# A change to a kernel

A Trainium2 kernel in Tile for eight cores. Each change is traced through the code before it is run; then its result is given, and at the end why.

## The inputs

From the reference program:

~~~python
kernel_name = 'mk_prb_d1_jaxref_r8_ab3586'
~~~

The reference program's inputs, by name, type and shape, before any split over the cores:

~~~text
L0_attn_input_seq_embs: bfloat16 [1, 2048, 256]
L0_attn_Wq: bfloat16 [256, 256]
L0_attn_Wk: bfloat16 [256, 256]
L0_attn_Wv: bfloat16 [256, 256]
L0_ffn_w_ln1: bfloat16 [256]
L0_ffn_wq: bfloat16 [256, 256]
L0_ffn_bq: bfloat16 [256]
L0_ffn_wk: bfloat16 [256, 256]
L0_ffn_bk: bfloat16 [256]
L0_ffn_wv: bfloat16 [256, 256]
L0_ffn_bv: bfloat16 [256]
L0_ffn_wo: bfloat16 [256, 256]
L0_ffn_w_ln2: bfloat16 [256]
L0_ffn_w_router: bfloat16 [256, 8]
L0_ffn_w_gate_e: bfloat16 [8, 256, 176]
L0_ffn_w_up_e: bfloat16 [8, 256, 176]
L0_ffn_w_down_e: bfloat16 [8, 176, 256]
L0_ffn_w_sh_gate: bfloat16 [256, 704]
L0_ffn_w_sh_up: bfloat16 [256, 704]
L0_ffn_w_sh_down: bfloat16 [704, 256]
L0_ffn_w_sh_eg: bfloat16 [256, 1]
~~~

## The kernel

This version passes the check below. Lines that stand in the diff are not repeated here, as marked.

~~~python
# ... lines 1 to 8 stand in the diff
I32 = mybir.dt.int32
A = mybir.AluOpType
# ... lines 11 to 39 stand in the diff
            if h < 15 - dp:
                mA[dp, h] = -30000.0
    cm = np.where(np.arange(128)[None, :] <= np.arange(128)[:, None], 0.0, -30000.0)
# ... lines 43 to 55 stand in the diff
    out = outs[0]
    I = {k.replace("L0_ffn_", "").replace("L0_attn_", "a_"): v[tuple([slice(None)] * len(v.shape))] for k, v in ins.items()}
# ... lines 58 to 111 stand in the diff
        sel9 = t_([9, 17 * 128], FH, "sel9")
        SP.dma_start(out=sel9[:], in_=C["sel9"][:, :])
        wg = t_([128, 2, 2112], BF, "wg")
        wu = t_([128, 2, 2112], BF, "wu")
        for w, ne, nsh in ((wg, "w_gate_e", "w_sh_gate"), (wu, "w_up_e", "w_sh_up")):
            for kt in range(2):
                SP.dma_start(out=w[:, kt, 0:1408].rearrange("p (e i) -> p e i", e=8),
                             in_=I[ne][:, 128 * kt:128 * kt + 128, :].rearrange("e p i -> p e i"))
            SP.dma_start(out=w[:, :, 1408:2112], in_=I[nsh].rearrange("(t p) i -> p t i", p=128))
        wd = t_([128, 17, 256], BF, "wd")
# ... lines 122 to 230 stand in the diff
            pmt = psm()
# ... lines 232 to 379 stand in the diff
            V.tensor_scalar(nl1[:], t8[:, 0:1], -1.0, None, A.mult)
# ... lines 381 to 423 stand in the diff
~~~

## The check

Each version is built for the chip and then run in the instruction-level simulator with its race detector on. The run must end, and the outputs must be finite and agree with the reference within bounds. A version can fail by a data race, a semaphore race, a deadlock, NaN or inf, wrong values, a read of memory that it has not written, or a refusal by the build. The simulator fills memory that was never written with NaN and refuses most reads of bytes that still belong to an earlier tile. Tile gives a tile its slot at its first write; tiles of one tag take their slots in the order in which the code first writes them, while other ready work may be reordered; a deadlock over slots is found when the kernel is built.

## Change 1, to the kernel above

~~~diff
--- before.py
+++ after.py
@@ -1,8 +1,9 @@
+import contextlib
 import numpy as np
 import ml_dtypes
 import concourse.bass as bass
+from concourse.kernels.custom_comms.mesh import tile_mesh_allgather_device
 from concourse import mybir
-from concourse.kernels.custom_comms.mesh import tile_mesh_allgather_device
 F32 = mybir.dt.float32
 BF = mybir.dt.bfloat16
 FH = mybir.dt.float16
@@ -11,29 +12,16 @@
 ACT = mybir.ActivationFunctionType
 AX = mybir.AxisListType
 RG = [list(range(8))]
-SHIFT = 30.0
+SHIFT = 73.0
 def input_shard_spec():
-    c8 = ("core_a", "core_b", "hbm")
-    return {
-        "L0_ffn_wq": (None, c8), "L0_ffn_wk": (None, c8), "L0_ffn_wv": (None, c8),
-        "L0_ffn_bq": (c8,), "L0_ffn_bk": (c8,), "L0_ffn_bv": (c8,),
-    }
+    return {}
 def _consts():
-    bf = ml_dtypes.bfloat16
     inv = 1.0 / 1000000.0 ** (np.arange(0, 16, 2, dtype=np.float64) / 16)
-    ang = np.arange(2048, dtype=np.float64)[None, :] * inv[:, None]
-    ang = np.concatenate([ang, ang], 0)
+    ang = np.arange(2048, dtype=np.float64)[:, None] * inv[None, :]
+    ang = np.concatenate([ang, ang], 1)
     cos, sin = np.cos(ang), np.sin(ang)
-    sgn = np.where(np.arange(16) < 8, -1.0, 1.0)[:, None]
-    grp = np.concatenate([cos, sin * sgn], 0)
-    tab = np.concatenate([grp * 0.25, grp * 0.25, grp, grp], 0)
-    selq = np.zeros((128, 128)); selk = np.zeros((128, 128))
-    for g in range(4):
-        h = g % 2
-        for d in range(16):
-            for cs in range(2):
-                selq[h * 32 + cs * 16 + d, 32 * g + 1 + d] = 1
-                selk[64 + h * 32 + cs * 16 + d, 32 * g + 1 + d] = 1
+    sgn = np.where(np.arange(16) < 8, -1.0, 1.0)[None, :]
+    rt = np.concatenate([cos * 0.25, sin * sgn * 0.25, cos, sin * sgn], 1)
     mA = np.zeros((16, 16))
     for dp in range(16):
         for h in range(16):
@@ -43,13 +31,10 @@
     sel9 = np.zeros((9, 17 * 128))
     for c in range(2112):
         sel9[min(c // 176, 8), c] = 1
-    onek = np.zeros((128, 1)); onek[::32] = 1
     return dict(
-        tab=tab.astype(np.float16),
-        ch=np.concatenate([np.eye(128), selq, selk, cm], 1).astype(np.float16),
-        cb=np.concatenate([np.eye(128), np.tile(mA.reshape(1, 256), (128, 1))], 1).astype(bf),
+        rt=rt.astype(np.float16),
+        ch=np.concatenate([np.eye(128), cm, np.tile(mA.reshape(1, 256), (128, 1))], 1).astype(np.float16),
         sel9=sel9.astype(np.float16),
-        onek=onek.astype(np.float32),
     )
 def kernel(tc, ins, outs):
     nc = tc.nc
@@ -58,54 +43,46 @@
     x = I["a_input_seq_embs"]
     C = {k: nc.inline_tensor(v, name="cst_" + k) for k, v in _consts().items()}
     V, S, G, T, SP = nc.vector, nc.scalar, nc.gpsimd, nc.tensor, nc.sync
-    import contextlib
     with contextlib.ExitStack() as st:
         sb = st.enter_context(tc.sbuf_pool(name="sb", bufs=1))
         wk = st.enter_context(tc.sbuf_pool(name="wk", bufs=2))
-        pp = st.enter_context(tc.sbuf_pool(name="pp", bufs=4))
-        ps_s = st.enter_context(tc.psum_pool(name="ps_s", bufs=2))
+        pp = st.enter_context(tc.sbuf_pool(name="pp", bufs=6))
+        ps_s = st.enter_context(tc.psum_pool(name="ps_s", bufs=3))
         ps_a = st.enter_context(tc.psum_pool(name="ps_a", bufs=1))
-        ps_m = st.enter_context(tc.psum_pool(name="ps_m", bufs=3))
+        ps_m = st.enter_context(tc.psum_pool(name="ps_m", bufs=1))
         def t_(shape, dt, name, pool=sb, **k):
             return pool.tile(shape, dt, name=name, **k)
         def psm(dt=F32, n=512):
             return ps_m.tile([128, n], dt, name="m", tag="m")
+        def pss(dt=F32, n=512):
+            return ps_s.tile([128, 2, n], dt, name="s", tag="s")
+        avb = ps_a.tile([128, 512], F32, name="avb")
+        av = avb[:, 0:256]
         pid = SP.partition_id()
-        xall = t_([128, 16, 256], BF, "xall")
-        xv = x[0].rearrange("(j p) c -> p j c", p=128)
-        SP.dma_start(out=xall[:, 0:4, :], in_=xv[:, 0:4, :])
+        xo = t_([128, 2, 256], BF, "xo")
+        rt = t_([128, 2, 64], FH, "rt")
+        xv = x[0].rearrange("(t n) c -> n t c", t=2)
+        SP.dma_start(out=xo[:], in_=xv[bass.ds(pid * 128, 128)])
+        rv = C["rt"][:, :].rearrange("(t n) c -> n t c", t=2)
+        SP.dma_start(out=rt[:], in_=rv[bass.ds(pid * 128, 128)])
         ch = t_([128, 512], FH, "ch")
         S.dma_start(out=ch[:], in_=C["ch"][:, :])
-        identh, selq, selk, cmask = (ch[:, 128 * i:128 * i + 128] for i in range(4))
-        wst = t_([128, 2, 3, 32], BF, "wst")
+        identh, cmask, maskA = ch[:, 0:128], ch[:, 128:256], ch[:, 256:512]
+        wst = t_([128, 2, 768], BF, "wst")
         for i, n in enumerate(["wq", "wk", "wv"]):
-            S.dma_start(out=wst[:, :, i, :], in_=I[n].rearrange("(t p) c -> p t c", p=128))
+            S.dma_start(out=wst[:, :, 256 * i:256 * i + 256], in_=I[n].rearrange("(t p) c -> p t c", p=128))
         wln1 = t_([128, 2], BF, "wln1")
         S.dma_start(out=wln1[:], in_=I["w_ln1"].rearrange("(t p) -> p t", p=128))
-        wln2 = t_([128, 2], BF, "wln2")
-        brow = t_([1, 96], BF, "brow")
+        bia = t_([128, 768], BF, "bia")
         for i, n in enumerate(["bq", "bk", "bv"]):
-            S.dma_start(out=brow[:, 32 * i:32 * i + 32], in_=I[n].unsqueeze(0))
-        onek = t_([128, 1], F32, "onek")
-        S.dma_start(out=onek[:], in_=C["onek"][:, :])
-        tab = t_([128, 2048], FH, "tab")
-        SP.dma_start(out=tab[:, 0:512], in_=C["tab"][:, 0:512])
-        for c in range(1, 4):
-            SP.dma_start(out=xall[:, 4 * c:4 * c + 4, :], in_=xv[:, 4 * c:4 * c + 4, :])
-        SP.dma_start(out=tab[:, 512:2048], in_=C["tab"][:, 512:2048])
-        xo = t_([128, 2, 256], BF, "xo")
-        for c in range(4):
-            SP.dma_start(out=xo[(c % 2) * 64:(c % 2) * 64 + 64, c // 2, :],
-                         in_=x[0, bass.ds(pid * 64 + 512 * c, 64), :])
-        cb = t_([128, 384], BF, "cb")
-        SP.dma_start(out=cb[:], in_=C["cb"][:, :])
-        identb, maskA = cb[:, 0:128], cb[:, 128:384]
+            SP.dma_start(out=bia[:, 256 * i:256 * i + 256], in_=I[n].unsqueeze(0).to_broadcast([128, 256]))
         wA = t_([128, 3, 2, 256], BF, "wA")
         for i, n in enumerate(["a_Wq", "a_Wk", "a_Wv"]):
             SP.dma_start(out=wA[:, i, :, :], in_=I[n].rearrange("(t p) c -> p t c", p=128))
+        wo = t_([128, 2, 256], BF, "wo")
+        SP.dma_start(out=wo[:], in_=I["wo"].rearrange("(s p) c -> p s c", p=128))
+        wln2 = t_([128, 2], BF, "wln2")
         SP.dma_start(out=wln2[:], in_=I["w_ln2"].rearrange("(t p) -> p t", p=128))
-        wo = t_([32, 8, 256], BF, "wo")
-        SP.dma_start(out=wo[:], in_=I["wo"].rearrange("(s p) c -> p s c", p=32))
         wr = t_([128, 2, 9], BF, "wr")
         SP.dma_start(out=wr[:, :, 0:8], in_=I["w_router"].rearrange("(t p) e -> p t e", p=128))
         SP.dma_start(out=wr[:, :, 8:9], in_=I["w_sh_eg"].rearrange("(t p) e -> p t e", p=128))
@@ -122,109 +99,121 @@
         SP.dma_start(out=wd[:, 0:11, :], in_=I["w_down_e"].rearrange("e i h -> (e i) h").rearrange("(t p) h -> p t h", p=128))
         SP.dma_start(out=wd[:, 11:16, :], in_=I["w_sh_down"][0:640, :].rearrange("(t p) h -> p t h", p=128))
         SP.dma_start(out=wd[0:64, 16, :], in_=I["w_sh_down"][640:704, :])
-        vext = t_([128, 16, 2, 64], BF, "vext")
-        G.memset(vext[:], 1.0)
+        qa = [t_([128, 1024], FH, f"qa{t}") for t in range(2)]
+        ka = [t_([128, 1024], FH, f"ka{t}") for t in range(2)]
+        qf = [t_([128, 1024], FH, f"qf{t}") for t in range(2)]
+        vext = [t_([128, 8, 64], BF, f"vext{t}") for t in range(2)]
+        vsend = [t_([128, 8, 2, 32], BF, f"vsend{t}") for t in range(2)]
+        for t in range(2):
+            G.memset(qa[t][:], 0.0)
+            G.memset(ka[t][:], 0.0)
+            for g in range(4):
+                G.memset(ka[t][32 * g:32 * g + 1, :], 1.0)
+            G.memset(vsend[t][:, :, :, 16:32], 0.0)
+            G.memset(vsend[t][:, :, :, 16:17], 1.0)
         mt = t_([128, 16, 4, 32], FH, "mt")
         G.memset(mt[:], 0.0)
-        kpad = t_([128, 2, 272], BF, "kpad")
-        vpad = t_([128, 2, 272], BF, "vpad")
+        kpad = t_([128, 2, 272], FH, "kpad")
+        vpad = t_([128, 2, 272], FH, "vpad")
         G.memset(kpad[:], 0.0)
         G.memset(vpad[:], 0.0)
-        ones1 = t_([1, 128], BF, "ones1")
-        G.memset(ones1[:], 1.0)
-        w1 = t_([128, 2, 128], FH, "w1")
-        wv = t_([128, 2, 32], FH, "wv")
-        w1f = t_([128, 2], F32, "w1f")
-        V.tensor_copy(w1f[:], wln1[:])
-        for kt in range(2):
-            d = w1[:, kt, :].rearrange("p (q s e) -> p q s e", q=4, s=2)
-            s_ = wst[:, kt, 0:2, :].rearrange("p a b -> p (a b)").rearrange("p (q e) -> p q e", q=4)
-            sc = w1f[:, kt:kt + 1]
-            G.tensor_scalar(d[:, :, 0, :], s_, sc, None, A.mult)
-            G.tensor_scalar(d[:, :, 1, 0:8], s_[:, :, 8:16], sc, None, A.mult)
-            G.tensor_scalar(d[:, :, 1, 8:16], s_[:, :, 0:8], sc, None, A.mult)
-            G.tensor_scalar(wv[:, kt, :], wst[:, kt, 2, :], sc, None, A.mult)
-        b1 = t_([1, 128], BF, "b1")
-        bd = b1[:].rearrange("o (q s e) -> o q s e", q=4, s=2)
-        bs = brow[:, 0:64].rearrange("o (q e) -> o q e", q=4)
-        G.tensor_copy(bd[:, :, 0, :], bs)
-        G.tensor_copy(bd[:, :, 1, 0:8], bs[:, :, 8:16])
-        G.tensor_copy(bd[:, :, 1, 8:16], bs[:, :, 0:8])
-        bps = psm()
-        T.matmul(bps[:, 0:1], lhsT=b1[:], rhs=ones1[:, 0:1], start=True, stop=True)
-        T.matmul(bps[:, 32:64], lhsT=ones1[:], rhs=brow[:, 64:96], start=True, stop=True)
-        bqk = t_([128, 1], F32, "bqk")
-        bv = t_([128, 32], F32, "bv")
-        V.tensor_copy(bqk[:], bps[:, 0:1])
-        V.tensor_copy(bv[:], bps[:, 32:64])
         def rsqrt(y, v, shape, pool):
             i = pool.tile(shape, I32, name="rsi", tag="rsi")
             V.tensor_scalar(i[:], v.bitcast(I32), 1, None, A.logical_shift_right)
             V.tensor_scalar(y.bitcast(I32), i[:], -1.0, 1597463007.0, A.mult, A.add)
             a = pool.tile(shape, F32, name="rsa", tag="rsa")
-            for _ in range(3):
+            for _ in range(2):
                 V.tensor_tensor(out=a[:], in0=v, in1=y, op=A.mult)
                 V.scalar_tensor_tensor(out=a[:], in0=a[:], scalar=-0.5, in1=y, op0=A.mult, op1=A.mult)
                 V.scalar_tensor_tensor(out=y, in0=a[:], scalar=1.5, in1=y, op0=A.add, op1=A.mult)
-        def stats(src, n, pre):
-            s6 = wk.tile([128, n, 6], F32, name="s6" + pre)
-            mv = wk.tile([128, n, 2], F32, name="mv" + pre)
-            for j in range(n):
-                V.bn_stats(s6[:, j, :], src[:, j, :])
-                V.bn_aggr(mv[:, j, :], s6[:, j, :])
-            return mv
-        hT = t_([128, 2, 2048], FH, "hT")
-        qa = t_([128, 2048], FH, "qa")
-        qf = t_([128, 2048], FH, "qf")
-        ka = t_([128, 2048], FH, "ka")
-        def qkv(c):
-            sl = slice(512 * c, 512 * c + 512)
-            mv = stats(xall[:, 4 * c:4 * c + 4, :], 4, "")
-            vs = wk.tile([128, 4], F32, name="vs")
-            V.tensor_scalar(vs[:], mv[:, :, 1], 1.0 + 1e-6, 1e-11, A.mult, A.add)
-            r = wk.tile([128, 4], F32, name="r")
-            rsqrt(r[:], vs[:], [128, 4], wk)
-            h16 = wk.tile([128, 4, 256], FH, name="h16")
-            for j in range(4):
-                e = V if c == 0 else G
-                e.tensor_scalar(h16[:, j, :], xall[:, 4 * c + j, :], mv[:, j, 0:1], r[:, j:j + 1], A.subtract, A.mult)
-            pt = psm(FH, 1024)
-            ptv = pt[:].rearrange("p (k t) -> p k t", k=2)
-            for j in range(4):
-                for kt in range(2):
-                    T.transpose(ptv[:, kt, 128 * j:128 * j + 128], h16[:, j, 128 * kt:128 * kt + 128], identh)
-            V.tensor_copy(hT[:, :, sl], ptv)
-            pq = psm()
-            for kt in range(2):
-                T.matmul(pq[:], lhsT=w1[:, kt, :], rhs=hT[:, kt, sl], start=kt == 0, stop=kt == 1)
-            pv = psm()
-            for j in range(4):
-                for kt in range(2):
-                    T.matmul(pv[:, 32 * j:32 * j + 32], lhsT=hT[:, kt, 512 * c + 128 * j:512 * c + 128 * j + 128],
-                             rhs=wv[:, kt, :], start=kt == 0, stop=kt == 1)
-            u = wk.tile([128, 512], FH, name="u")
-            V.scalar_tensor_tensor(out=u[:], in0=pq[:], scalar=bqk[:], in1=tab[:, sl], op0=A.add, op1=A.mult)
-            pk = psm()
-            T.matmul(pk[:], lhsT=selk, rhs=u[:], start=True, stop=True)
-            V.tensor_scalar(ka[:, sl], pk[:], onek[:], None, A.add)
-            pqa = psm()
-            T.matmul(pqa[:], lhsT=selq, rhs=u[:], start=True, stop=True)
-            V.tensor_copy(qa[:, sl], pqa[:])
-            for dup in range(2):
-                V.tensor_tensor(out=vext[:, 4 * c:4 * c + 4, :, 16 * dup:16 * dup + 16],
-                                in0=pv[:, 0:128].rearrange("p (j h e) -> p j h e", j=4, h=2),
-                                in1=bv[:].rearrange("p (h e) -> p h e", h=2).unsqueeze(1).to_broadcast([128, 4, 2, 16]), op=A.add)
-            mx = ps_s.tile([128, 2, 512], F32, name="s", tag="s")
-            for j in range(4):
-                for h in range(2):
-                    first = c == 0 and j == 0
-                    if first:
-                        T.matmul(mx[:, h, 0:128], lhsT=identh, rhs=cmask, start=True, stop=False)
-                    T.matmul(mx[:, h, 128 * j:128 * j + 128],
-                             lhsT=qa[32 * h:32 * h + 32, 512 * c + 128 * j:512 * c + 128 * j + 128],
-                             rhs=ka[32 * h:32 * h + 32, 0:128], start=not first, stop=True, tile_position=(32 * h, 0))
+        s6 = t_([128, 2, 6], F32, "s6")
+        mv = t_([128, 2, 2], F32, "mv")
+        xc = t_([128, 2, 256], FH, "xc")
+        for t in range(2):
+            V.bn_stats(s6[:, t, :], xo[:, t, :])
+            V.bn_aggr(mv[:, t, :], s6[:, t, :])
+            V.tensor_scalar(xc[:, t, :], xo[:, t, :], mv[:, t, 0:1], None, A.subtract)
+        vs = t_([128, 2, 2], F32, "vs")
+        V.tensor_scalar(vs[:, 0, :], mv[:, :, 1], 1.0 + 1e-6, 1e-11, A.mult, A.add)
+        V.tensor_scalar(vs[:, 1, :], mv[:, :, 1], 1e-5, None, A.add)
+        sd = t_([128, 2, 2], F32, "sd")
+        S.activation(sd[:], vs[:], ACT.Sqrt)
+        rr = t_([128, 2, 2], F32, "rr")
+        V.reciprocal(rr[:], sd[:])
+        w1f = t_([128, 2], F32, "w1f")
+        G.tensor_copy(w1f[:], wln1[:])
+        w2f = t_([128, 2], F32, "w2f")
+        G.tensor_copy(w2f[:], wln2[:])
+        hT = t_([128, 2, 2, 128], FH, "hT")
+        for t in range(2):
+            pt = pss(FH, 1024)
+            for kt in range(2):
+                T.transpose(pt[:, kt, 0:128], xc[:, t, 128 * kt:128 * kt + 128], identh)
+            V.tensor_scalar(hT[:, t, 0, :], pt[:, 0, 0:128], w1f[:, 0:1], None, A.mult)
+            S.activation(hT[:, t, 1, :], pt[:, 1, 0:128], ACT.Copy, scale=w1f[:, 1:2])
+            pj = pss()
+            for kt in range(2):
+                T.matmul(pj[:, 0, :], lhsT=hT[:, t, kt, :], rhs=wst[:, kt, 0:512], start=kt == 0, stop=kt == 1)
+            for kt in range(2):
+                T.matmul(pj[:, 1, 0:256], lhsT=hT[:, t, kt, :], rhs=wst[:, kt, 512:768], start=kt == 0, stop=kt == 1)
+            qk = wk.tile([128, 2, 16, 16], FH, name="qk")
+            V.scalar_tensor_tensor(out=qk[:].rearrange("p x h d -> p (x h d)"), in0=pj[:, 0, :], scalar=rr[:, 0, t:t + 1],
+                                   in1=bia[:, 0:512], op0=A.mult, op1=A.add)
+            rtv = rt[:, t, :].rearrange("p (x s e) -> p x s e", x=2, s=2)
+            t1 = wk.tile([128, 2, 16, 16], FH, name="t1")
+            t2 = wk.tile([128, 2, 16, 16], FH, name="t2")
+            V.tensor_tensor(out=t1[:], in0=qk[:], in1=rtv[:, :, 0, :].unsqueeze(2).to_broadcast([128, 2, 16, 16]), op=A.mult)
+            for hf in range(2):
+                V.tensor_tensor(out=t2[:, :, :, 8 * hf:8 * hf + 8], in0=qk[:, :, :, 8 - 8 * hf:16 - 8 * hf],
+                                in1=rtv[:, :, 1, 8 * hf:8 * hf + 8].unsqueeze(2).to_broadcast([128, 2, 16, 8]), op=A.mult)
+            qkp = wk.tile([128, 2, 2, 8, 16], FH, name="qkp")
+            for x_ in range(2):
+                V.tensor_tensor(out=qkp[:, x_].rearrange("p e s d -> p s e d"),
+                                in0=t1[:, x_].rearrange("p (s e) d -> p s e d", e=2),
+                                in1=t2[:, x_].rearrange("p (s e) d -> p s e d", e=2), op=A.add)
+            pq = psm(FH, 1024)
+            for i in range(4):
+                T.transpose(pq[:, 128 * i:128 * i + 128], qkp[:, i // 2, i % 2].rearrange("p s d -> p (s d)"), identh)
+            qkT = t_([128, 4, 128], FH, f"qkT{t}")
+            S.activation(qkT[:].rearrange("p i n -> p (i n)"), pq[:, 0:512], ACT.Copy)
+            V.scalar_tensor_tensor(out=vsend[t][:, :, :, 0:16], in0=pj[:, 1, 0:256].rearrange("p (s h d) -> p s h d", s=8, h=2),
+                                   scalar=rr[:, 0, t:t + 1],
+                                   in1=bia[:, 512:768].rearrange("p (s h d) -> p s h d", s=8, h=2), op0=A.mult, op1=A.add)
+            with tc.collective(replica_groups=RG, shared_outs=[qa[t][:], ka[t][:], vext[t][:]], sems=2) as cc:
+                s1, s2 = cc.sems
+                n = 0
+                for i in range(4):
+                    dst = (qa, ka)[i // 2][t]
+                    for dup in range(2):
+                        g = 32 * (i % 2 + 2 * dup) + 1
+                        n += cc.remote_dma_broadcast_einops(dst[g:g + 16, :].rearrange("d (r n) -> d r n", r=8), qkT[:, i, :],
+                                                            remote_sem=s1, rearrange="R (S d) n -> S d R n")
+                n2 = cc.remote_dma_broadcast_einops(vext[t][:], vsend[t][:].rearrange("p s h f -> p s (h f)"),
+                                                    remote_sem=s2, rearrange="R p S f -> S p R f")
+                cc.wait_inc(s1, n, acquire=[qa[t][:], ka[t][:]])
+                cc.wait_inc(s2, n2, acquire=[vext[t][:]])
+        def prep(c):
+            t, lc = c // 2, 512 * (c % 2)
             m8 = wk.tile([128, 2, 4], F32, name="m8")
-            V.tensor_reduce(m8[:], mx[:].rearrange("p h (j k) -> p h j k", j=4), axis=AX.X, op=A.max, negate=True)
+            if c == 0:
+                for j in range(4):
+                    mx = pss()
+                    for h in range(2):
+                        q_ = qa[0][32 * h:32 * h + 32, 128 * j:128 * j + 128]
+                        T.matmul(mx[:, h, 128 * j:128 * j + 128], lhsT=identh, rhs=cmask, start=True, stop=False)
+                        T.matmul(mx[:, h, 128 * j:128 * j + 128], lhsT=q_, rhs=ka[0][32 * h:32 * h + 32, 128 * j:128 * j + 128],
+                                 start=False, stop=True, tile_position=(32 * h, 0))
+                        if j:
+                            T.matmul(mx[:, h, 0:128 * j], lhsT=q_, rhs=ka[0][32 * h:32 * h + 32, 0:128 * j],
+                                     start=True, stop=True, tile_position=(32 * h, 0))
+                    V.tensor_reduce(m8[:, :, j], mx[:, :, 0:128 * j + 128], axis=AX.X, op=A.max, negate=True)
+            else:
+                mx = pss()
+                for j in range(4):
+                    for h in range(2):
+                        T.matmul(mx[:, h, 128 * j:128 * j + 128], lhsT=qa[t][32 * h:32 * h + 32, lc + 128 * j:lc + 128 * j + 128],
+                                 rhs=ka[0][32 * h:32 * h + 32, 0:128], start=True, stop=True, tile_position=(32 * h, 0))
+                V.tensor_reduce(m8[:], mx[:].rearrange("p h (j k) -> p h j k", j=4), axis=AX.X, op=A.max, negate=True)
             for dup in range(2):
                 V.tensor_scalar(mt[:, 4 * c:4 * c + 4, 2 * dup:2 * dup + 2, 0].rearrange("p j h -> p h j"),
                                 m8[:], -SHIFT, None, A.add)
@@ -232,148 +221,176 @@
             for j in range(4):
                 T.matmul(pmt[:, 128 * j:128 * j + 128], lhsT=mt[:, 4 * c + j, :, :].rearrange("p g e -> p (g e)"),
                          rhs=identh, start=True, stop=True)
-            V.tensor_tensor(out=qf[:, sl], in0=pmt[:], in1=qa[:, sl], op=A.add)
-        ctx = t_([128, 4, 512], FH, "ctx")
-        def attn(c):
-            av = ps_a.tile([128, 512], F32, name="av", tag="av")
-            nkb = 4 * c + 4
-            for kb in range(nkb):
-                w0 = max(0, kb - 4 * c) * 128
-                s = ps_s.tile([128, 2, 512], F32, name="s", tag="s")
+            V.tensor_tensor(out=qf[t][:, lc:lc + 512], in0=pmt[:], in1=qa[t][:, lc:lc + 512], op=A.add)
+        csend = [t_([128, 8, 2, 32], F32, f"csend{t}") for t in range(2)]
+        crecv = [t_([128, 16, 32], F32, f"crecv{t}") for t in range(2)]
+        ptiles = {}
+        def scores(c, kb):
+            t, lc = c // 2, 512 * (c % 2)
+            w0 = max(0, kb - 4 * c) * 128
+            s = pss()
+            for h in range(2):
+                g = 32 * (h + 2 * (kb % 2))
+                T.matmul(s[:, h, w0:512], lhsT=ka[kb // 8][g:g + 32, 128 * (kb % 8):128 * (kb % 8) + 128],
+                         rhs=qf[t][g:g + 32, lc + w0:lc + 512], start=True, stop=True, tile_position=(g, 0))
+            return s
+        def expo(c, kb, s):
+            w0 = max(0, kb - 4 * c) * 128
+            p = pp.tile([128, 2, 512], BF, name="p")
+            S.activation(p[:, :, w0:512], s[:, :, w0:512], ACT.Exp)
+            if kb >= 4 * c:
+                G.affine_select(out=p[:, :, w0:w0 + 128], in_=p[:, :, w0:w0 + 128], pattern=[[0, 2], [1, 128]],
+                                compare_op=A.is_ge, fill=0.0, base=0, channel_multiplier=-1)
+            ptiles[c, kb] = p
+        def avm(c, kb):
+            b0 = max(0, kb - 4 * c)
+            p = ptiles.pop((c, kb))
+            for h in range(2):
+                for j in range(4):
+                    T.matmul(av[32 * j:32 * j + 32, 128 * h + 32 * b0:128 * h + 128].rearrange("p (b i) -> p b i", i=32),
+                             lhsT=vext[kb // 8][:, kb % 8, 32 * h:32 * h + 32],
+                             rhs=p[:, h, :].rearrange("k (b j i) -> k j b i", j=4, i=32)[:, j, b0:, :],
+                             start=kb == 0 and h == 0, stop=kb == 4 * c + 3 and h == 1, tile_position=(0, 32 * j))
+            if kb == 4 * c + 3:
                 for h in range(2):
-                    T.matmul(s[:, h, w0:512], lhsT=ka[32 * h:32 * h + 32, 128 * kb:128 * kb + 128],
-                             rhs=qf[32 * h:32 * h + 32, 512 * c + w0:512 * c + 512], start=True, stop=True,
-                             tile_position=(32 * h, 0))
-                p = pp.tile([128, 2, 512], BF, name="p")
-                S.activation(p[:, :, w0:512], s[:, :, w0:512], ACT.Exp)
-                if kb >= 4 * c:
-                    G.affine_select(out=p[:, :, w0:w0 + 128], in_=p[:, :, w0:w0 + 128], pattern=[[0, 2], [1, 128]],
-                                    compare_op=A.is_ge, fill=0.0, base=0, channel_multiplier=-1)
-                for h in range(2):
-                    T.matmul(av[64 * h:64 * h + 64, w0:512], lhsT=vext[:, kb, h, :], rhs=p[:, h, w0:512],
-                             start=kb == 0, stop=kb == nkb - 1, tile_position=(0, 64 * h))
-            rl = wk.tile([128, 512], F32, name="rl")
-            for h in range(2):
-                V.reciprocal(rl[64 * h:64 * h + 32, :], av[64 * h + 32:64 * h + 64, :])
-                V.tensor_tensor(out=ctx[64 * h:64 * h + 32, c, :], in0=av[64 * h:64 * h + 32, :],
-                                in1=rl[64 * h:64 * h + 32, :], op=A.mult)
-        qkv(0)
-        attn(0)
-        qkv(1)
-        attn(1)
-        qkv(2)
-        attn(2)
-        qkv(3)
-        attn(3)
-        mvo = stats(xo, 2, "o")
-        vo = sb.tile([128, 2], F32, name="vo")
-        V.tensor_scalar(vo[:], mvo[:, :, 1], 1e-5, None, A.add)
-        ro = sb.tile([128, 2], F32, name="ro")
-        rsqrt(ro[:], vo[:], [128, 2], sb)
+                    V.transpose(csend[c // 2][:, 4 * (c % 2):4 * (c % 2) + 4, h, :],
+                                av[:, 128 * h:128 * h + 128].rearrange("p (b e) -> p b e", e=32))
+                if c % 2 == 1:
+                    t = c // 2
+                    with tc.collective(replica_groups=RG, shared_outs=[crecv[t][:]], sems=1) as cc:
+                        (rs,) = cc.sems
+                        n = cc.remote_dma_broadcast_einops(crecv[t][:].rearrange("p (r h) f -> p r (h f)", h=2),
+                                                           csend[t][:].rearrange("p s h f -> p s (h f)"),
+                                                           remote_sem=rs, rearrange="R p S f -> S p R f")
+                        cc.wait_inc(rs, n, acquire=[crecv[t][:]])
         xn = t_([128, 2, 256], F32, "xn")
-        xnb = t_([128, 2, 256], BF, "xnb")
-        for t in range(2):
-            V.tensor_scalar(xn[:, t, :], xo[:, t, :], mvo[:, t, 0:1], ro[:, t:t + 1], A.subtract, A.mult)
-            V.tensor_copy(xnb[:, t, :], xn[:, t, :])
-        xnT = t_([128, 2, 256], BF, "xnT")
-        px = psm(BF, 1024)
-        pxv = px[:, 0:512].rearrange("p (k t) -> p k t", k=2)
-        for t in range(2):
-            for kt in range(2):
-                T.transpose(pxv[:, kt, 128 * t:128 * t + 128], xnb[:, t, 128 * kt:128 * kt + 128], identb)
-        V.tensor_copy(xnT[:], pxv)
+        xnb = t_([128, 2, 256], FH, "xnb")
+        xnT = t_([128, 2, 2, 128], FH, "xnT")
         waT = t_([128, 2, 3, 256], BF, "waT")
-        for i in range(3):
-            pw = psm(BF, 1024)
-            pwv = pw[:, 0:512].rearrange("p (k o) -> p k o", k=2)
-            for it in range(2):
-                for ot in range(2):
-                    T.transpose(pwv[:, it, 128 * ot:128 * ot + 128], wA[:, i, ot, 128 * it:128 * it + 128], identb)
-            for it in range(2):
-                V.tensor_copy(waT[:, it, i, :].rearrange("p (d h) -> p h d", d=16),
-                              pwv[:, it, :].rearrange("p (h d) -> p h d", h=16))
         base = t_([128, 2, 256], F32, "base")
-        def win(tl, t, outer, inner):
+        bx = t_([128, 2, 256], F32, "bx")
+        identb = t_([128, 128], BF, "identb")
+        G.tensor_copy(identb[:], identh)
+        def prepA():
+            for t in range(2):
+                V.tensor_scalar(xn[:, t, :], xo[:, t, :], mv[:, t, 0:1], rr[:, 1, t:t + 1], A.subtract, A.mult)
+                G.tensor_copy(xnb[:, t, :], xn[:, t, :])
+                yield
+            for i in range(3):
+                pw = psm(BF, 1024)
+                pwv = pw[:, 0:512].rearrange("p (k o) -> p k o", k=2)
+                for it in range(2):
+                    for ot in range(2):
+                        T.transpose(pwv[:, it, 128 * ot:128 * ot + 128], wA[:, i, ot, 128 * it:128 * it + 128], identb)
+                V.tensor_copy(waT[:, :, i, :].rearrange("p k (d h) -> p k h d", d=16),
+                              pwv.rearrange("p k (h d) -> p k h d", h=16))
+                yield
+            px = psm(FH, 1024)
+            pxv = px[:, 0:512].rearrange("p (t k n) -> p t k n", t=2, k=2)
+            for t in range(2):
+                for kt in range(2):
+                    T.transpose(pxv[:, t, kt, :], xnb[:, t, 128 * kt:128 * kt + 128], identh)
+            V.tensor_copy(xnT[:], pxv)
+            yield
+        def win(tl, t, outer, inner, d0, nd):
             b = tl[:, t, :]
-            return bass.AP(b.tensor, b.offset + 1, [b.ap[0], (outer, 16), (inner, 16), (1, 16)])
-        for t in range(2):
-            pa = ps_s.tile([128, 2, 512], F32, name="s", tag="s")
-            for it in range(2):
-                T.matmul(pa[:, 0, :], lhsT=xnT[:, it, 128 * t:128 * t + 128], rhs=waT[:, it, 0:2, :].rearrange("p a b -> p (a b)"),
-                         start=it == 0, stop=it == 1)
-                T.matmul(pa[:, 1, 0:256], lhsT=xnT[:, it, 128 * t:128 * t + 128], rhs=waT[:, it, 2, :],
-                         start=it == 0, stop=it == 1)
-            qA = wk.tile([128, 256], BF, name="qA")
-            V.tensor_copy(qA[:], pa[:, 0, 0:256])
-            V.tensor_copy(kpad[:, t, 16:272], pa[:, 0, 256:512])
-            V.tensor_copy(vpad[:, t, 16:272], pa[:, 1, 0:256])
-            prod = t_([128, 16, 16, 16], BF, "prod", wk)
-            V.tensor_tensor(out=prod[:], in0=qA[:].rearrange("p (d h) -> p d h", d=16).unsqueeze(2).to_broadcast([128, 16, 16, 16]),
-                            in1=win(kpad, t, 16, 1), op=A.mult)
-            pS = psm()
-            T.matmul(pS[:, 0:256], lhsT=identb, rhs=maskA, start=True, stop=False)
-            for d in range(16):
-                T.matmul(pS[:, 0:256], lhsT=identb, rhs=prod[:, d, :, :].rearrange("p a b -> p (a b)"), start=False, stop=d == 15)
+            return bass.AP(b.tensor, b.offset + 1 + d0 * outer, [b.ap[0], (outer, nd), (inner, 16), (1, 16)])
+        def branchA(t, eng):
+            qA = wk.tile([128, 256], FH, name="qA")
+            for i in range(3):
+                if i == 0:
+                    pa = psm()
+                if i == 2:
+                    pa = psm()
+                o = pa[:, 256 * (i % 2):256 * (i % 2) + 256]
+                for it in range(2):
+                    T.matmul(o, lhsT=xnT[:, t, it, :], rhs=waT[:, it, i, :], start=it == 0, stop=it == 1)
+                V.tensor_copy((qA[:], kpad[:, t, 16:272], vpad[:, t, 16:272])[i], o)
+                yield
+            prod = t_([128, 16, 16, 16], FH, "prod", wk)
+            hp = t_([128, 8, 16, 16], FH, "hp", wk)
+            def products(mk):
+                for d0 in range(0, 16, 4):
+                    eng.tensor_tensor(out=prod[:, d0:d0 + 4], in0=mk(d0)[0], in1=mk(d0)[1], op=A.mult)
+                    if d0 >= 8:
+                        V.tensor_tensor(out=hp[:, d0 - 8:d0 - 4], in0=prod[:, d0 - 8:d0 - 4], in1=prod[:, d0:d0 + 4], op=A.add)
+                    yield
+            qv = qA[:].rearrange("p (d h) -> p d h", d=16)
+            yield from products(lambda d0: (qv[:, d0:d0 + 4].unsqueeze(2).to_broadcast([128, 4, 16, 16]),
+                                            win(kpad, t, 16, 1, d0, 4)))
+            m2 = psm()[:, 0:256]
+            T.matmul(m2, lhsT=identh, rhs=maskA, start=True, stop=False)
+            for d in range(8):
+                T.matmul(m2, lhsT=identh, rhs=hp[:, d, :, :].rearrange("p a b -> p (a b)"), start=False, stop=d == 7)
+            yield
             mA = wk.tile([128, 16], F32, name="mA")
-            pSv = pS[:, 0:256].rearrange("p (e h) -> p e h", e=16)
+            pSv = m2.rearrange("p (e h) -> p e h", e=16)
             V.tensor_reduce(mA[:], pSv.rearrange("p e h -> p h e"), axis=AX.X, op=A.max)
             dA = wk.tile([128, 16, 16], F32, name="dA")
             V.tensor_tensor(out=dA[:], in0=pSv, in1=mA[:].unsqueeze(1).to_broadcast([128, 16, 16]), op=A.subtract)
-            pA = wk.tile([128, 16, 16], BF, name="pA")
+            pA = wk.tile([128, 16, 16], FH, name="pA")
             S.activation(pA[:], dA[:], ACT.Exp)
+            yield
             lA = wk.tile([128, 16], F32, name="lA")
             V.tensor_reduce(lA[:], pA[:].rearrange("p e h -> p h e"), axis=AX.X, op=A.add)
             rA = wk.tile([128, 16], F32, name="rA")
             V.reciprocal(rA[:], lA[:])
-            tmp = t_([128, 16, 16, 16], BF, "prod", wk, tag="prod")
-            V.tensor_tensor(out=tmp[:], in0=pA[:].unsqueeze(2).to_broadcast([128, 16, 16, 16]), in1=win(vpad, t, 1, 16), op=A.mult)
-            pO = psm()
-            for d in range(16):
-                T.matmul(pO[:, 0:256], lhsT=identb, rhs=tmp[:, d, :, :].rearrange("p a b -> p (a b)"), start=d == 0, stop=d == 15)
+            prod = t_([128, 16, 16, 16], FH, "prod", wk, tag="prod")
+            hp = t_([128, 8, 16, 16], FH, "hp", wk, tag="hp")
+            yield from products(lambda d0: (pA[:, d0:d0 + 4].unsqueeze(2).to_broadcast([128, 4, 16, 16]),
+                                            win(vpad, t, 1, 16, d0, 4)))
+            m2 = psm()[:, 0:256]
+            for d in range(8):
+                T.matmul(m2, lhsT=identh, rhs=hp[:, d, :, :].rearrange("p a b -> p (a b)"), start=d == 0, stop=d == 7)
+            yield
             oA = wk.tile([128, 256], F32, name="oA")
-            V.tensor_tensor(out=oA[:].rearrange("p (h d) -> p h d", h=16), in0=pO[:, 0:256].rearrange("p (d h) -> p h d", d=16),
+            V.tensor_tensor(out=oA[:].rearrange("p (h d) -> p h d", h=16), in0=m2.rearrange("p (d h) -> p h d", d=16),
                             in1=rA[:].unsqueeze(2).to_broadcast([128, 16, 16]), op=A.mult)
-            V.tensor_tensor(out=base[:, t, :], in0=oA[:], in1=xo[:, t, :], op=A.add)
-        crecv = t_([32, 8, 256], FH, "crecv")
-        with tc.collective(replica_groups=RG, shared_outs=[crecv[:]], sems=1) as cc:
-            (recv,) = cc.sems
-            n = 0
-            for c in range(4):
-                for h in range(2):
-                    n += cc.remote_dma_broadcast_einops(
-                        crecv[16 * h:16 * h + 16, :, 64 * c:64 * c + 64],
-                        ctx[64 * h:64 * h + 16, c, :].rearrange("p (s f) -> p s f", s=8),
-                        remote_sem=recv, rearrange="R p S f -> S p R f")
-            cc.wait_inc(recv, n, acquire=[crecv[:]])
-        h2T = t_([128, 2, 256], FH, "h2T")
-        combT = t_([9, 256], FH, "combT")
-        w2f = t_([128, 2], F32, "w2f")
-        V.tensor_copy(w2f[:], wln2[:])
-        for t in range(2):
+            G.tensor_tensor(out=bx[:, t, :], in0=oA[:], in1=xo[:, t, :], op=A.add)
+            yield
+        oall = [t_([128, 8, 256], BF, f"oall{t}") for t in range(2)]
+        def tail(t, last):
+            rl = wk.tile([128, 16], F32, name="rl")
+            V.reciprocal(rl[:], crecv[t][:, :, 16])
+            cn = wk.tile([128, 256], FH, name="cn")
+            V.tensor_tensor(out=cn[:].rearrange("p (h d) -> p h d", h=16), in0=crecv[t][:, :, 0:16],
+                            in1=rl[:].unsqueeze(2).to_broadcast([128, 16, 16]), op=A.mult)
+            yield
+            pt = psm(FH, 1024)
+            for kt in range(2):
+                T.transpose(pt[:, 128 * kt:128 * kt + 128], cn[:, 128 * kt:128 * kt + 128], identh)
+            cT = wk.tile([128, 2, 128], FH, name="cT")
+            V.tensor_copy(cT[:].rearrange("p k n -> p (k n)"), pt[:, 0:256])
+            yield
             po = psm()
-            for s_ in range(8):
-                T.matmul(po[:, 0:256], lhsT=crecv[:, s_, 128 * t:128 * t + 128], rhs=wo[:, s_, :], start=s_ == 0, stop=s_ == 7)
+            for kt in range(2):
+                T.matmul(po[:, 0:256], lhsT=cT[:, kt, :], rhs=wo[:, kt, :], start=kt == 0, stop=kt == 1)
             x2 = wk.tile([128, 256], F32, name="x2")
             V.tensor_tensor(out=x2[:], in0=po[:, 0:256], in1=xn[:, t, :], op=A.add)
-            V.tensor_tensor(out=base[:, t, :], in0=base[:, t, :], in1=x2[:], op=A.add)
+            yield
             sq = wk.tile([128, 256], F32, name="sq")
             ss = wk.tile([128, 1], F32, name="ss")
             S.activation(sq[:], x2[:], ACT.Square, accum_out=ss[:])
+            G.tensor_tensor(out=base[:, t, :], in0=bx[:, t, :], in1=x2[:], op=A.add)
             V.tensor_scalar(ss[:], ss[:], 1.0 / 256, 1e-6, A.mult, A.add)
             r2 = wk.tile([128, 1], F32, name="r2")
             rsqrt(r2[:], ss[:], [128, 1], wk)
             h2 = wk.tile([128, 256], FH, name="h2")
             V.tensor_scalar(h2[:], x2[:], r2[:], None, A.mult)
+            yield
             ph = psm(FH, 1024)
             for kt in range(2):
                 T.transpose(ph[:, 128 * kt:128 * kt + 128], h2[:, 128 * kt:128 * kt + 128], identh)
-            for kt in range(2):
-                V.tensor_scalar(h2T[:, kt, 128 * t:128 * t + 128], ph[:, 128 * kt:128 * kt + 128], w2f[:, kt:kt + 1], None, A.mult)
+            h2T = wk.tile([128, 2, 128], FH, name="h2T")
+            for kt in range(2):
+                V.tensor_scalar(h2T[:, kt, :], ph[:, 128 * kt:128 * kt + 128], w2f[:, kt:kt + 1], None, A.mult)
+            yield
             pl = psm()
             for kt in range(2):
-                T.matmul(pl[:, 0:9], lhsT=h2T[:, kt, 128 * t:128 * t + 128], rhs=wr[:, kt, :], start=kt == 0, stop=kt == 1)
+                T.matmul(pl[:, 0:9], lhsT=h2T[:, kt, :], rhs=wr[:, kt, :], start=kt == 0, stop=kt == 1)
             lg = wk.tile([128, 9], F32, name="lg")
             V.tensor_copy(lg[:], pl[:, 0:9])
+            yield
             t8 = wk.tile([128, 8], F32, name="t8")
             V.max(t8[:], lg[:, 0:8])
             nl1 = wk.tile([128, 1], F32, name="nl1")
@@ -381,43 +398,96 @@
             ee = wk.tile([128, 8], F32, name="ee")
             es = wk.tile([128, 1], F32, name="es")
             S.activation(ee[:], lg[:, 0:8], ACT.Exp, bias=nl1[:], accum_out=es[:])
+            th = wk.tile([128, 1], F32, name="th")
+            S.activation(th[:], lg[:, 8:9], ACT.Tanh, scale=0.5)
             V.reciprocal(es[:], es[:])
             cm9 = wk.tile([128, 9], F32, name="cm9")
             V.scalar_tensor_tensor(out=cm9[:, 0:8], in0=lg[:, 0:8], scalar=t8[:, 1:2], in1=ee[:], op0=A.is_ge, op1=A.mult)
-            th = wk.tile([128, 1], F32, name="th")
-            S.activation(th[:], lg[:, 8:9], ACT.Tanh, scale=0.5)
             cmh = wk.tile([128, 9], FH, name="cmh")
-            V.tensor_scalar(cmh[:, 0:8], cm9[:, 0:8], es[:], None, A.mult)
-            V.tensor_scalar(cmh[:, 8:9], th[:], 0.5, 0.5, A.mult, A.add)
+            f = 0.5
+            V.tensor_scalar(cmh[:, 0:8], cm9[:, 0:8], es[:], f, A.mult, A.mult)
+            V.tensor_scalar(cmh[:, 8:9], th[:], 0.5 * f, 0.5 * f, A.mult, A.add)
+            yield
             pc = psm(FH, 1024)
             T.transpose(pc[0:9, 0:128], cmh[:], identh)
-            V.tensor_copy(combT[:, 128 * t:128 * t + 128], pc[0:9, 0:128])
-        act = t_([128, 17, 256], BF, "act")
-        for it in range(17):
-            m = 128 if it < 16 else 64
-            gu = ps_s.tile([128, 2, 512], F32, name="s", tag="s")
-            for kt in range(2):
-                T.matmul(gu[0:m, 0, 0:256], lhsT=wg[:, kt, 128 * it:128 * it + m], rhs=h2T[:, kt, :], start=kt == 0, stop=kt == 1)
-            for kt in range(2):
-                T.matmul(gu[0:m, 0, 256:512], lhsT=wu[:, kt, 128 * it:128 * it + m], rhs=h2T[:, kt, :], start=kt == 0, stop=kt == 1)
-            T.matmul(gu[0:m, 1, 0:256], lhsT=sel9[:, 128 * it:128 * it + m], rhs=combT[:], start=True, stop=True)
-            sg = wk.tile([128, 256], BF, name="sg")
-            S.activation(sg[0:m, :], gu[0:m, 0, 0:256], ACT.Silu)
-            cbs = wk.tile([128, 256], BF, name="cbs")
-            S.activation(cbs[0:m, :], gu[0:m, 1, 0:256], ACT.Copy)
-            tu = wk.tile([128, 256], BF, name="tu")
-            V.tensor_tensor(out=tu[0:m, :], in0=gu[0:m, 0, 256:512], in1=sg[0:m, :], op=A.mult)
-            V.tensor_tensor(out=act[0:m, it, :], in0=tu[0:m, :], in1=cbs[0:m, :], op=A.mult)
-        og = t_([128, 2, 256], BF, "og")
-        for t in range(2):
-            py = psm()
+            combT = wk.tile([9, 128], FH, name="combT")
+            V.tensor_copy(combT[:], pc[0:9, 0:128])
+            yield
+            cbs = wk.tile([128, 17, 128], BF, name="cbs")
+            act = wk.tile([128, 17, 128], BF, name="act")
+            for i0 in range(0, 17, 4):
+                n = min(4, 17 - i0)
+                m = 128 if i0 < 16 else 64
+                pb = psm()
+                for i in range(n):
+                    T.matmul(pb[0:m, 128 * i:128 * i + 128], lhsT=sel9[:, 128 * (i0 + i):128 * (i0 + i) + m], rhs=combT[:],
+                             start=True, stop=True)
+                S.activation(cbs[0:m, i0:i0 + n, :].rearrange("p i n -> p (i n)"), pb[0:m, 0:128 * n], ACT.Copy)
+                yield
+            step = 4 if last else 2
+            for i0 in range(0, 17, step):
+                n = min(step, 17 - i0)
+                m = 128 if i0 < 16 else 64
+                if last:
+                    gu = pss()
+                    pg, pu = gu[:, 0, :], gu[:, 1, :]
+                else:
+                    gu = psm()
+                    pg, pu = gu[:, 0:256], gu[:, 256:512]
+                for p_, w in ((pg, wg), (pu, wu)):
+                    for i in range(n):
+                        for kt in range(2):
+                            T.matmul(p_[0:m, 128 * i:128 * i + 128], lhsT=w[:, kt, 128 * (i0 + i):128 * (i0 + i) + m],
+                                     rhs=h2T[:, kt, :], start=kt == 0, stop=kt == 1)
+                nn = 128 * n
+                th2 = wk.tile([128, 512], BF, name="th2")
+                S.activation(th2[0:m, 0:nn], pg[0:m, 0:nn], ACT.Tanh, scale=0.5)
+                tu = wk.tile([128, 512], BF, name="tu")
+                V.scalar_tensor_tensor(out=tu[0:m, 0:nn], in0=th2[0:m, 0:nn], scalar=1.0, in1=pg[0:m, 0:nn], op0=A.add, op1=A.mult)
+                tv = wk.tile([128, 512], BF, name="tv")
+                V.tensor_tensor(out=tv[0:m, 0:nn], in0=tu[0:m, 0:nn], in1=pu[0:m, 0:nn], op=A.mult)
+                V.tensor_tensor(out=act[0:m, i0:i0 + n, :].rearrange("p i n -> p (i n)"), in0=tv[0:m, 0:nn],
+                                in1=cbs[0:m, i0:i0 + n, :].rearrange("p i n -> p (i n)"), op=A.mult)
+                yield
+            m2 = psm()[:, 0:256]
             for it in range(17):
                 m = 128 if it < 16 else 64
-                T.matmul(py[:, 0:256], lhsT=act[0:m, it, 128 * t:128 * t + 128], rhs=wd[0:m, it, :], start=it == 0, stop=it == 16)
-            V.tensor_tensor(out=og[:, t, :], in0=py[:, 0:256], in1=base[:, t, :], op=A.add)
-        oall = t_([128, 8, 2, 256], BF, "oall")
-        tile_mesh_allgather_device(tc, oall[:].rearrange("p r t f -> p r (t f)"), og[:].rearrange("p t f -> p (t f)"),
-                                   "R p f -> S p R f", replica_groups=RG)
-        ov = out[0].rearrange("(c r i) f -> c i r f", c=4, r=8)
-        for c in range(4):
-            SP.dma_start(out=ov[c], in_=oall[(c % 2) * 64:(c % 2) * 64 + 64, :, c // 2, :])
+                T.matmul(m2, lhsT=act[0:m, it, :], rhs=wd[0:m, it, :], start=it == 0, stop=it == 16)
+            og = wk.tile([128, 256], BF, name="og")
+            V.tensor_tensor(out=og[:], in0=m2, in1=base[:, t, :], op=A.add)
+            yield
+            tile_mesh_allgather_device(tc, oall[t][:], og[:], "R p f -> S p R f", replica_groups=RG, stream="out")
+            SP.dma_start(out=out[0, 1024 * t:1024 * t + 1024, :].rearrange("(r p) f -> p r f", p=128), in_=oall[t][:])
+            yield
+        units = [(c, kb) for c in range(4) for kb in range(4 * c + 4)]
+        import itertools
+        fill1 = itertools.chain(prepA(), branchA(0, G), branchA(1, G))
+        fill2 = tail(0, False)
+        def pump(g, n):
+            for _ in range(n):
+                if next(g, 0) == 0:
+                    break
+        prep(0)
+        prev = []
+        for u in range(0, len(units), 2):
+            pair = units[u:u + 2]
+            c, kb = pair[0]
+            ss = [scores(*k) for k in pair]
+            for k, s in zip(pair, ss):
+                expo(*k, s)
+            for k in prev:
+                avm(*k)
+            prev = pair
+            if kb == max(0, 4 * c - 2) and c < 3:
+                prep(c + 1)
+            if c < 2:
+                pump(fill1, 3)
+            else:
+                pump(fill1, 1)
+                pump(fill2, 2)
+        for k in prev:
+            avm(*k)
+        pump(fill1, 100)
+        pump(fill2, 100)
+        for _ in tail(1, True):
+            pass
~~~

### Trace

1. Hunks, in order.
 - Imports: `contextlib` is moved up and the mesh import is reordered.
 - Constants: `SHIFT` 30 to 73, no input sharding, new token-major `rt`, `ch` now holding identity, `cmask` and `maskA`.
 - Pools: `pp` 6, `ps_s` 3, `ps_m` 1, one fixed `avb`. Loads of `xo`, `rt`, full `wst`, `bia` and 128-row `wo`.
 - Projection per token half `t`, then a collective into `qa[t]`, `ka[t]`, `vext[t]` with two semaphores.
 - `prep`, `scores`, `expo`, `avm`, a collective into `crecv[t]`.
 - `prepA`, `branchA`, `tail` as generators. New tiles `bx`, `hp`, `csend`. Output by a mesh allgather with `stream="out"`.
 - Driver: pairs of units, with `pump(fill1, ...)` and `pump(fill2, ...)`.

2. PSUM space. `pss` is `[128, 2, 512]` F32 = 4096 bytes = 2 banks, times 3 = 6. `avb` is 1 bank and `ps_m` is 1 bank. The total is 8 of 8, so it fits.

3. Token layout. `xv[bass.ds(pid * 128, 128)]` of "(t n) c -> n t c" gives core r the tokens 1024t + 128r + p. `rt` takes the same slice. The destination "d (r n)" with r=8 puts sender r at columns 128r, and `vext[kb // 8][:, kb % 8, ...]` picks block kb = 8t + r. These agree.

4. Heads. `qkp` splits heads as 2s + e. `qkT[:, i, :]` has rows (s d), so receiver S takes rows 16S to 16S+15 for i = 2x + e. They land at partitions 32(e + 2dup) + 1. Row 32g holds 0 in `qa` and 1 in `ka` from the memsets, and `qf` adds `mt` there. Does a peer write overtake the memsets? The tiles are named in `shared_outs`, and a collective's ready signals tell the peers when they may write, so no race follows from the printed lines.

5. `SHIFT = 73.0`. The largest weight in the sampled keys is about e^-73 = 2e-32, a normal number in F32 and BF16. The offset held in fp16 is constant per query and cancels through `V.reciprocal(rl[:], crecv[t][:, :, 16])`. No fault shows.

6. `avm` accumulation. `start=kb == 0 and h == 0` runs j = 0..3 first, each in its own quadrant (32j). The PSUM page of the Trainium skill states that the start clears the bits of a whole bank on the quadrants written. So h = 1 at kb = 0, with start False, overwrites clear columns 128..255, and later kb add. For kb = 4c+3, b0 = 3 and only columns 96..127 of each half are written. `V.transpose` reads all 256 columns, all written since kb = 0. This closes.

7. Slots of tag "m" with one buffer. Which tiles live across a `yield`? `pa` between i = 0 and i = 1, and `m2` before its readers. The remaining readers of `pa` and `m2` need only `xnT`, `waT`, `rA` and the like, none from another "m" tile written in between. Such work is ready and may be scheduled ahead, so no slot cycle is established.

8. Generator counts. `prepA` yields 2 + 3 + 1 = 6. `branchA` yields 3 (q, k, v), 4 (`products`), 1, 1, 4, 1, 1 = 15. For t = 0 these are trips 7 to 21 of `fill1`:
 - 7-9 projections;
 - 10-13 first products;
 - 14 `m2`;
 - 15 exponent;
 - 16-19 second products;
 - 20 output `m2`;
 - 21 `oA` and `G.tensor_tensor(out=bx[:, t, :], in0=oA[:], in1=xo[:, t, :], op=A.add)`.

9. Driver by hand. c = 0 has 4 units = 2 iterations. c = 1 has 8 = 4 iterations. Each does `pump(fill1, 3)`, so `fill1` stands at 18 when c = 2 begins. Then each iteration does `pump(fill1, 1)` followed by `pump(fill2, 2)`.
 - c=2, kb=0: `fill1` trip 19. `prev` holds units (1,6) and (1,7), so `avm` has just issued the collective into `crecv[0]`. `fill2` trips 1 (`cn`) and 2 (`cT`) read it, correctly ordered.
 - c=2, kb=2: `fill1` trip 20 (the `m2` matmuls), then `fill2` trips 3 (`po`, `x2`) and 4.
 - c=2, kb=4: `fill1` trip 21, the write of `bx[:, 0, :]`.

10. Does `tail` trip 4 need `bx`? After the yield that follows `x2`, it runs `G.tensor_tensor(out=base[:, t, :], in0=bx[:, t, :], in1=x2[:], op=A.add)` with t = 0. That read is traced at kb = 2, one iteration before the first write at kb = 4. Could an earlier line have filled `bx`? Its only other mention is `bx = t_([128, 2, 256], F32, "bx")`, with no memset and no DMA. Could Tile reorder the write ahead of the read? Dependencies follow program order, so the later write is a write after read and must wait. Nothing orders the value into place.

11. Recount of the one number that decides. Is the yield in the q, k, v loop inside the loop? Yes, after `V.tensor_copy((qA[:], kpad..., vpad...)[i], o)` at loop depth, giving 3. `products` yields once for each d0 in 0, 4, 8, 12, giving 4. Trip 21 stands. For `tail`, the yields follow `cn`, `cT`, `x2` and `h2`, so the `base` line lies in trip 4. Two trips per iteration put it in the second c = 2 iteration. The miss is one trip.

12. Remaining places. `tail(1, True)` runs after `pump(fill1, 100)`, so `bx[:, 1, :]` is written by then. `pa` of `branchA(1)` straddles trips 22 and 23 with `pc` in between, covered by step 7. `identb` is passed without `[:]`, and `stream="out"` goes to an imported function. The printed lines do not settle either.

13. Weighing. The read of `bx[:, 0, :]` before any write is fixed by the trace order on every core and every schedule. It would be met as a read of a tile with no writer, at build or as NaN-filled bytes in the simulator. A slot complaint at build is the lesser alternative, since the slot comes only with the first write. The forecast is a read of memory that was never written.

Verdict before the run: it reads memory that it has not written, or goes out of bounds (chance of passing: 5 in 100).

### Result

The version read memory that it had not written, or went out of bounds.

~~~text
concourse.bass_interp.WorkerFailure: Worker process crashed during simulation: 1 (exit code 1), 4 (exit code 1), 5 (exit code 1), 6 (exit code 1), 7 (exit code 1), 8 (exit code 1)
Worker 1 raised RuntimeError: Attempt to read data for sbuf tensor bx_301 (id: 61) accessed memory that's uninitialized
(The other workers' errors are in this exception's `raised`, and on stderr.)
~~~

## Trying a fix

Step 10 found this fault. Worker 1's uninitialized tile `bx_301` is `bx`, read by `tail` trip 4 before `fill1` trip 21 writes `bx[:, 0, :]`. The repair must trace trip 21 first; three trips per iteration also keep each "m" tile of `fill1` inside one pump.

~~~diff
--- before.py
+++ after.py
@@ -484,5 +484,5 @@
                 pump(fill1, 3)
             else:
-                pump(fill1, 1)
+                pump(fill1, 3)
                 pump(fill2, 2)
         for k in prev:
~~~

Trips 19 to 21 now come in the first c = 2 iteration, before any `fill2` trip, and the 36 trips end with c = 2. Trips 22 to 24 hold all of `pa`, and each `m2` is written and read within one pump, so no "m" tile of `fill1` straddles `tail`. Tile shapes and space stay the same. The risk is a later fault hidden by this one, in the output gather or the `crecv` collective; a pass is more likely. Chance of passing: 77 in 100.

The patched version passed the check.

The run confirms that the read of `bx` now has a writer, and that the build and simulator find nothing further; the patched version was not run on a chip. The patch cures the fault by pacing: the write is now traced first, so Tile orders the read after it. It gives up the slower pace: `fill1` ends with c = 2, so none of it is left for c = 3. The order still rests on the pump counts. The "m" tiles kept inside one pump are not shown to have been needed.

## Why change 1 failed

Tile takes dependencies from program order, so a read traced before the first write of its bytes has no producer, and the later write becomes a write-after-read. This rests on the code's trace order and the run's message.

Before the change, one straight loop wrote `base[:, t, :]`, and the loop that added `x2` to it stood after that one, so no count could turn the two round.

A chip would be harmed too: the add would take whatever bytes lay in `bx`, and `og` would carry them to the output (not run).

The trace in hindsight. Steps 8 to 11 decided it, and their counts hold. Step 9 is wrong in one detail: it says that trips 1 and 2 read `crecv[0]`, but trip 2 reads `cn`. Step 13 left build or simulator open; the run got as far as the simulator. So the build accepted what steps 7 and 12 left open: the "m" slots, `identb` without `[:]` and `stream="out"`. Step 4 asserts the ready signals without a printed line; the patched version keeps these collectives and shows no race. No second fault showed.

To carry over. When straight code is turned into generators pumped side by side, count the yields on both sides of every tile passed between them, and check that the writer's trip is traced before the reader's.
